# State-space long convolution per head with a top-1 gated expert layer

A Trainium2 kernel in raw Bass, and a series of changes to it. Each change is traced through the code, then its result is given.

The kernel loops over H heads; each step works on several heads at once, with later heads being prepared while earlier ones are finished. The gpsimd, scalar and vector engines build decay tables and split operands into high and low parts, and the tensor engine forms the convolution in `psY` from Toeplitz blocks `Thi`/`Tlo` and carried states. A kernel column goes through `kdram` and comes back skewed as `Traw`. Masked results go through a routed low-rank expert layer in `psZ` and `psO`, and `add` puts the input back before the rows are stored from `ost`. Each engine runs its own program, and only counted semaphores order them; many buffers have two or four slots chosen by `h.s2` or `h.s4`.

## The inputs

The reference program's inputs, by name, type and shape:

~~~text
x: float32 [128, 64, 1024]
itok_B_8_3872: int32 [128]
L0_cond_log_dt: float32 [64]
L0_cond_C: float32 [64, 64, 2]
L0_cond_log_A_real: float32 [64, 64]
L0_cond_A_imag: float32 [64, 64]
L0_cond_D: float32 [64]
L0_ffn_route_w: float32 [8, 1024]
L0_ffn_A: float32 [8, 16, 1024]
L0_ffn_Bw: float32 [8, 1024, 16]
~~~

## The kernel

This version passes the check below. Parts that the changes do not touch are left out, as marked.

~~~python
import concourse.bass as bass
import numpy as np
from concourse import mybir
from contextlib import ExitStack
F32 = mybir.dt.float32
F32R = mybir.dt.float32r
I32 = mybir.dt.int32
ALU = mybir.AluOpType
ACT = mybir.ActivationFunctionType
AX = mybir.AxisListType
P = 128
ROUND = 12582912.0
TURN = 6.283185
def conv_ffn_kernel(nc, x, lens, log_dt, Cw, log_A_real, A_imag, D, route_w, Aw, Bw, out):
    B, H, L = x.shape
    N = A_imag.shape[1]
    E, R, _ = Aw.shape
    ER = E * R
    NB = L // P
    NE = NB // 2
    Q = 2 * P
    NS = NE - 1
    NW = ER + E
    HALF = L // 2
# ... lines 25 to 27 left out
    with ctx:
        def sb(name, shape, dt=F32):
            return ctx.enter_context(nc.sbuf_tensor(name, shape, dt))
        def bank(name):
            return ctx.enter_context(nc.psum_tensor(name, [P, 512], F32))
        def sem(name):
            return ctx.enter_context(nc.semaphore(name))
# ... lines 35 to 55 left out
        V, VH, VL, RHO = range(4)
# ... lines 57 to 61 left out
        RHO_PARTS = [(0, H // 8), (H // 8, 3 * H // 8), (H // 2, H // 2)]
# ... lines 63 to 82 left out
        CA = sb("CA", [H, 2, N])
# ... lines 84 to 101 left out
        wave1 = sb("wave1", [P, Q])
        Grev = [sb(f"Grev{s}", [P, Q]) for s in range(2)]
        Ghi = [sb(f"Ghi{s}", [P, Q], F32R) for s in range(4)]
        Glo = [sb(f"Glo{s}", [P, Q], F32R) for s in range(4)]
        Mx = [sb(f"Mx{s}", [P, P + 1]) for s in range(2)]
        kcol = [sb(f"kcol{s}", [P, 2]) for s in range(2)]
        Bhi = [sb(f"Bhi{s}", [P, 2, P], F32R) for s in range(2)]
        Blo = [sb(f"Blo{s}", [P, 2, P], F32R) for s in range(2)]
        Traw = [sb(f"Traw{s}", [P, Q]) for s in range(2)]
        Thi = [sb(f"Thi{s}", [P, 2, P], F32R) for s in range(2)]
        Tlo = [sb(f"Tlo{s}", [P, 2, P], F32R) for s in range(2)]
        Sf = [sb(f"Sf{s}", [P, NS * P]) for s in range(2)]
        brought = sb("brought", [P, P])
        Shi = [sb(f"Shi{s}", [P, NS * P], F32R) for s in range(2)]
        Slo = [sb(f"Slo{s}", [P, NS * P], F32R) for s in range(2)]
        Y = sb("Y", [P, 2, NE, P])
# ... lines 118 to 123 left out
        wlo = [sb(f"wlo{s}", [P, P], F32R) for s in range(2)]
        ost = [sb(f"ost{s}", [P, L]) for s in range(2)]
        kdram = nc.dram_tensor("kdram", [2, P + Q], F32, kind="Internal").ap()
        psX = [bank("psXe"), bank("psXo")]
        psY = [bank("psYe"), bank("psYo")]
        psS = bank("psS")
        psZ = bank("psZ")
        psO = [bank("psO0"), bank("psO1")]
        psB = psO[0][:, :].rearrange("p (j w) -> p j w", j=2)[:, :, 0:P + 1]
        psWh = psZ[:, 256:256 + P]
        in_logs = sem("in_logs")
        in_par = sem("in_par")
        in_len = sem("in_len")
        in_D = sem("in_D")
        in_rw = sem("in_rw")
        in_A = sem("in_A")
        in_B = sem("in_B")
# ... lines 141 to 164 left out
        x_in = [sem(f"x_in{s}") for s in range(4)]
        k_out = [sem(f"k_out{s}") for s in range(2)]
        t_in = [sem(f"t_in{s}") for s in range(2)]
        o_out = [sem(f"o_out{s}") for s in range(2)]
        turns_done = sem("turns_done")
        whole_done = sem("whole_done")
# ... lines 171 to 175 left out
        grev_done = sem("grev_done")
        ghi_done = sem("ghi_done")
        glo_done = sem("glo_done")
        mx_done = sem("mx_done")
        b_mm = sem("b_mm")
        kcol_done = sem("kcol_done")
        bhi_done = sem("bhi_done")
        blo_done = sem("blo_done")
        thi_done = sem("thi_done")
        tlo_done = sem("tlo_done")
        xt_done = sem("xt_done")
        xhi_done = sem("xhi_done")
        xeven_done = sem("xeven_done")
        xlo_even = sem("xlo_even")
        xlo_odd = sem("xlo_odd")
        s_mm = sem("s_mm")
        s0_copied = sem("s0_copied")
# ... lines 193 to 202 left out
        gate_done = sem("gate_done")
        wh_done = sem("wh_done")
        wh_turned = sem("wh_turned")
        whi_done = sem("whi_done")
        wlo_done = sem("wlo_done")
        up_mm = sem("up_mm")
        added = sem("added")
        block = ctx.enter_context(nc.Block())
        class Head:
            def __init__(self, n):
                self.n = n
                self.half = n // 2
                self.quarter = n // 4
                self.s2 = n % 2
                self.s4 = n % 4
                self.there = 0 <= n < H
        def is_head(h, *numbers):
            return h.n in numbers
        def exponents(eng, start, n):
            heads = slice(start, start + n)
            eng.tensor_tensor(rho16[:, heads, :],
                              tab1[:, RHO, heads].rearrange("p (h a) -> p h a", a=1).to_broadcast([P, n, G16]),
                              grid16[:, :].rearrange("p (a g) -> p a g", a=1).to_broadcast([P, n, G16]),
                              ALU.mult).then_inc(rho_done, 1)
        def need(eng, s, count):
            if count > 0:
                eng.wait_ge(s, count)
        def run_steps(step):
            for i in range(H + 1):
                step(lambda d, i=i: Head(i + d))
        def col(t, h):
            return t[:, h.n:h.n + 1]
        def eo(t, j):
            return t[:, j, :]
        @block.sync
        def _(sp):
            sp.dma_start(logs[:, 0:N], log_A_real).then_inc(in_logs, 16)
            sp.dma_start(A_im[:, :], A_imag).then_inc(in_par, 16)
            sp.dma_start(C_nat[:, :, :], Cw).then_inc(in_par, 16)
            def head_rows(t, h):
                return bass.AP(t.tensor, h.n * L, [[H * L, P], [1, L]])
            def load_x(h):
                need(sp, added, (h.n - 3) * 2)
                sp.dma_start(xt[h.s4][:, :], head_rows(x, h)).then_inc(x_in[h.s4], 16)
            def turn_kernel(h):
                need(sp, thi_done, h.n - 1)
                need(sp, tlo_done, h.n - 1)
                need(sp, kcol_done, h.n * 2 + 2)
                with nc.allow_non_contiguous_dma(reason="a column of numbers"):
                    sp.dma_start(bass.AP(kdram.tensor, h.s2 * (P + Q), [[1, P], [P, 2], [1, 1]]),
                                 kcol[h.s2][:, :].rearrange("p (j a) -> p j a", a=1)).then_inc(k_out[h.s2], 16)
                need(sp, k_out[h.s2], h.half * 16 + 16)
                sp.dma_start(Traw[h.s2][:, :],
                             bass.AP(kdram.tensor, h.s2 * (P + Q), [[1, P], [1, Q]])
                             ).then_inc(t_in[h.s2], 16)
            def store_half(h, j):
                need(sp, added, h.n * 2 + j + 1)
                half = slice(j * 512, (j + 1) * 512)
                sp.dma_start(bass.AP(out.tensor, h.n * L + j * 512, [[H * L, P], [1, 512]]),
                             ost[h.s2][:, half]).then_inc(o_out[h.s2], 16)
            def store(h):
                need(sp, added, h.n * 2 + 2)
                sp.dma_start(head_rows(out, h), ost[h.s2][:, :]).then_inc(o_out[h.s2], 16)
            def step(head):
                if head(2).there:
                    load_x(head(2))
                    turn_kernel(head(2))
                if head(-1).there and not is_head(head(-1), H - 1):
                    store(head(-1))
            load_x(Head(0))
            sp.dma_start(A_nat[:, :], Aw.rearrange("e r d -> (e r) d")).then_inc(in_A, 16)
            sp.dma_start(route_nat[:, :], route_w).then_inc(in_rw, 16)
            sp.wait_ge(zero_row, 2)
            sp.dma_start(Dcol[P - 1:P, :], D.rearrange("(a h) -> a h", a=1)).then_inc(in_D, 16)
            for s in range(2):
                sp.dma_start(kdram[s:s + 1, Q:Q + P], zeros[:, :]).then_inc(pad_done, 16)
            with nc.allow_non_contiguous_dma(reason="expert rows of 16"):
                for e in range(E):
                    sp.dma_start(B_nat[:, :, e * R:(e + 1) * R],
                                 Bw[e].rearrange("(j p) r -> p j r", p=P)).then_inc(in_B, 16)
            sp.dma_start(lens_i[:, :], lens.partition_broadcast(P)).then_inc(in_len, 16)
            load_x(Head(1))
            sp.wait_ge(pad_done, 32)
            for n in range(2):
                turn_kernel(Head(n))
            run_steps(step)
            for j in range(2):
                store_half(Head(H - 1), j)
            for s in range(2):
                sp.wait_ge(o_out[s], 16 * (H // 2 + s))
                sp.wait_ge(k_out[s], 16 * (H // 2))
                sp.wait_ge(t_in[s], 16 * (H // 2))
        @block.gpsimd
        def _(pool):
            pool.memset(zeros[:, :], 0.0).then_inc(zero_row, 1)
            pool.memset(Dcol[:, :], 0.0).then_inc(zero_row, 1)
            pool.memset(ident[:, :], 0.0).then_inc(consts, 1)
            pool.memset(twin[:, :], 0.0).then_inc(consts, 1)
            pool.iota(egrid[:, :], pattern=[[-1, Q]], base=Q - 1, channel_multiplier=0,
# ... lines 302 to 308 left out
            pool.wait_ge(consts, 6)
            pool.affine_select(out=ident[:, :], in_=ident[:, :], compare_op=ALU.not_equal, fill=1.0,
                               base=0, pattern=[[-1, P]], channel_multiplier=1).then_inc(consts, 1)
            pool.affine_select(out=twin[:, :], in_=twin[:, :], compare_op=ALU.not_equal, fill=1.0,
# ... lines 313 to 321 left out
            def over(t):
                return t.rearrange("h (a n) -> h a n", a=1).to_broadcast([H, 2, N])
            pool.wait_ge(in_par, 32)
            pool.tensor_tensor(sq[:, 1, :], Ai, Ai, ALU.mult).then_inc(g_set, 1)
# ... lines 326 to 339 left out
            exponents(pool, *RHO_PARTS[2])
            def turn_parts(h):
                need(pool, whole_done, h.n + 1)
                need(pool, frac2_done, h.n - 1)
                pool.tensor_tensor(frac1[h.s2][:, :], whole[h.s2][:, :], turns_h[h.s2][:, :],
                                   ALU.subtract).then_inc(frac1_done, 1)
# ... lines 346 to 362 left out
            def g_lo(h):
                need(pool, ghi_done, h.n + 1)
                need(pool, y_mm, (h.n - 3) * 2)
                pool.tensor_tensor(Glo[h.s4][:, :], Grev[h.s2][:, ::-1], Ghi[h.s4][:, :].bitcast(F32),
                                   ALU.subtract).then_inc(glo_done, 1)
            def t_lo(h):
                need(pool, thi_done, h.n + 1)
                need(pool, y_mm, (h.n - 1) * 2)
                pool.tensor_tensor(Tlo[h.s2][:, :, :].rearrange("p a b -> p (a b)"), Traw[h.s2][:, ::-1],
                                   Thi[h.s2][:, :, :].rearrange("p a b -> p (a b)").bitcast(F32),
                                   ALU.subtract).then_inc(tlo_done, 1)
            def x_lo(h):
                need(pool, xeven_done, h.n + 1)
                need(pool, y_mm, (h.n - 1) * 2)
                pool.tensor_tensor(Xlo[h.s2][:, 0, :], xeven[:, :], Xhi[h.s2][:, 0, :].bitcast(F32),
                                   ALU.subtract).then_inc(xlo_even, 1)
            def s_lo(h):
                need(pool, shi_done, h.n + 1)
                need(pool, y_mm, (h.n - 1) * 2)
                pool.tensor_tensor(Slo[h.s2][:, :], Sf[h.s2][:, :], Shi[h.s2][:, :].bitcast(F32),
                                   ALU.subtract).then_inc(slo_done, 1)
            def step(head):
                if head(0).there and not is_head(head(0), 0):
                    s_lo(head(0))
                if head(1).there:
                    x_lo(head(1))
                if head(3).there:
                    g_table(head(3))
                if head(1).there:
                    t_lo(head(1))
                if head(3).there:
                    g_lo(head(3))
                if head(4).there:
                    turn_parts(head(4))
            first = [Head(n) for n in range(4)]
            turn_parts(first[0])
            x_lo(first[0])
            pool.wait_ge(mag_done, 2)
            g_table(first[0])
            turn_parts(first[1])
            g_table(first[1])
            g_lo(first[0])
            turn_parts(first[2])
            g_lo(first[1])
            t_lo(first[0])
            g_table(first[2])
            s_lo(first[0])
            turn_parts(first[3])
            g_lo(first[2])
            run_steps(step)
        @block.scalar
        def _(act):
            with nc.allow_non_contiguous_dma(reason="64 numbers"):
                act.dma_start(logs[:, N:N + 1], log_dt.rearrange("(h a) -> h a", a=1)).then_inc(in_logs, 16)
            act.wait_ge(cols_set, 2)
            act.activation(warm[:, :], quarter[:, :], ACT.Sin)
            def turns(h):
                need(act, frac1_done, h.n - 1)
                need(act, whole_done, h.n - 1)
                act.activation(turns_h[h.s2][:, :], egrid[:, :], ACT.Identity,
                               scale=col(tab1[:, VH, :], h), bias=quarter[:, :]).then_inc(turns_done, 1)
                act.activation(turns_t[h.s2][:, :], egrid[:, :], ACT.Identity,
                               scale=col(tab1[:, V, :], h), bias=quarter[:, :]).then_inc(turns_done, 1)
            def sines(h):
                need(act, frac_done, h.n + 1)
                need(act, wave1_done, h.n - 1)
                act.activation(wave[h.s2][:, :], fraction[h.s2][:, :], ACT.Sin, scale=TURN).then_inc(wave_done, 1)
            def g_hi(h):
                need(act, grev_done, h.n + 1)
                need(act, y_mm, (h.n - 3) * 2)
                act.activation(Ghi[h.s4][:, :], Grev[h.s2][:, ::-1], ACT.Copy).then_inc(ghi_done, 1)
            def m_matrix(h):
                need(act, b_mm, h.n - 1)
                for j, table in enumerate((M0, M1)):
                    act.activation(Mx[h.s2][:, j * N:(j + 1) * N], twin[:, j * N:(j + 1) * N], ACT.Copy,
                                   scale=col(tab2[:, table, :], h)).then_inc(mx_done, 1)
                act.activation(Mx[h.s2][:, P:P + 1], col(tab2[:, CK, :], h), ACT.Copy).then_inc(mx_done, 1)
            def b_hi(h):
                need(act, b_mm, h.n + 1)
                need(act, k_out[h.s2], h.half * 16)
                act.activation(kcol[h.s2][:, 0:1], psB[:, 0, P:P + 1], ACT.Copy).then_inc(kcol_done, 1)
                act.activation(kcol[h.s2][:, 1:2], psB[:, 1, P:P + 1], ACT.Identity,
                               bias=Dcol[:, h.n:h.n + 1]).then_inc(kcol_done, 1)
                need(act, s_mm, h.n - 1)
                act.activation(Bhi[h.s2][:, :, :], psB[:, :, 0:P], ACT.Copy).then_inc(bhi_done, 1)
            def t_hi(h):
                need(act, t_in[h.s2], h.half * 16 + 16)
                need(act, y_mm, (h.n - 1) * 2)
                act.activation(Thi[h.s2][:, :, :].rearrange("p a b -> p (a b)"), Traw[h.s2][:, ::-1],
                               ACT.Copy).then_inc(thi_done, 1)
            def x_hi(h, j):
                need(act, xt_done, h.n * 2 + j + 1)
                need(act, y_mm, (h.n - 1) * 2)
                act.activation(eo(Xhi[h.s2], j), psX[j][:, :], ACT.Copy).then_inc(xhi_done, 1)
            def x_even(h):
                need(act, xlo_even, h.n)
                act.activation(xeven[:, :], psX[0][:, :], ACT.Copy).then_inc(xeven_done, 1)
            def first_state(h):
                need(act, s_mm, h.n + 1)
                need(act, shi_done, h.n - 1)
                need(act, slo_done, h.n - 1)
                act.activation(Sf[h.s2][:, 0:P], psS[:, 0:P], ACT.Copy).then_inc(s0_copied, 1)
            def s_hi(h):
                need(act, s_carried, h.n * 2 + 2)
                need(act, y_mm, (h.n - 1) * 2)
                act.activation(Shi[h.s2][:, :], Sf[h.s2][:, :], ACT.Copy).then_inc(shi_done, 1)
            def w_hi(h):
                need(act, wh_turned, h.n + 1)
                need(act, up_mm, (h.n - 1) * 2)
                act.activation(whi[h.s2][:, :], psWh, ACT.Copy).then_inc(whi_done, 1)
            def step(head):
                if head(0).there and not is_head(head(0), 0):
                    first_state(head(0))
                if head(4).there:
                    turns(head(4))
                if head(3).there:
                    m_matrix(head(3))
                if head(1).there and not is_head(head(0), 0):
                    x_hi(head(1), 0)
                    x_hi(head(1), 1)
                if head(0).there and not is_head(head(0), 0):
                    s_hi(head(0))
                if head(1).there and not is_head(head(0), 0):
                    x_even(head(1))
                if head(2).there:
                    b_hi(head(2))
                if head(3).there:
                    sines(head(3))
                if head(1).there:
                    t_hi(head(1))
                if head(-1).there:
                    w_hi(head(-1))
                if head(3).there:
                    g_hi(head(3))
            first = [Head(n) for n in range(4)]
            x_hi(first[0], 0)
            x_hi(first[0], 1)
            x_even(first[0])
            act.wait_ge(tabs_turned, 1)
            act.activation(tab1[:, :, :], psY[0][:, 0:4 * H].rearrange("p (t h) -> p t h", h=H),
                           ACT.Copy).then_inc(tab_done, 1)
            act.wait_ge(phases_done, 1)
            act.activation(sine[:, :, :], phase[:, :, :], ACT.Sin, scale=TURN).then_inc(sines_done, 1)
# ... lines 506 to 514 left out
            act.activation(tab2[:, :, :], psY[1][:, 0:5 * H].rearrange("p (t h) -> p t h", h=H),
                           ACT.Copy).then_inc(tab_done, 1)
            act.wait_ge(tab_done, 2)
            m_matrix(first[0])
            turns(first[1])
            m_matrix(first[1])
            act.wait_ge(in_D, 16)
            b_hi(first[0])
            sines(first[1])
            turns(first[2])
            g_hi(first[0])
            b_hi(first[1])
            g_hi(first[1])
            for j in range(2):
                act.wait_ge(b_turned, j + 1)
                act.activation(Bw_hi[:, j * 512:(j + 1) * 512], psY[j][:, :],
                               ACT.Copy).then_inc(bhi_set, 1)
            t_hi(first[0])
            first_state(first[0])
# ... lines 534 to 538 left out
            turns(first[3])
            s_hi(first[0])
            g_hi(first[2])
            run_steps(step)
        @block.vector
        def _(dve):
            count = [0]
            def link(ins, but=0):
                count[0] += 1
                ins.then_inc(v_set, 1)
                dve.wait_ge(v_set, count[0] - but)
            TS, TT, STT = dve.tensor_scalar, dve.tensor_tensor, dve.scalar_tensor_tensor
            LOG2E, LN2_HI, LN2_LO = 1.4426950408889634, 0.693359375, -2.12194440e-4
            TAYLOR = (1 / 720, 1 / 120, 1 / 24, 1 / 6, 0.5, 1.0)
            def horner(p, r, c):
                return STT(p, p, c, r, ALU.add, ALU.mult)
            v, k, r, p, t = (ex[:, j, 0:N + 1] for j in range(5))
            dve.memset(quarter[0:N, :], -0.25).then_inc(cols_set, 1)
            dve.memset(quarter[N:P, :], 0.0).then_inc(cols_set, 1)
            dve.wait_ge(in_logs, 32)
            link(TS(v, logs[:, :], 88.0, -87.0, ALU.min, ALU.max))
            link(TS(k, v, LOG2E, ROUND, ALU.mult, ALU.add))
            link(TS(k, k, ROUND, None, ALU.subtract))
# ... lines 562 to 619 left out
            link(TS(t.bitcast(I32), t.bitcast(I32), 23, None, ALU.logical_shift_left), 1)
            TS(phase[:, :, :], phase[:, :, :], 0.5, -0.5, ALU.min, ALU.max).then_inc(phases_done, 1)
            dve.wait_ge(v_set, count[0])
            link(STT(er[:, :], p, 1.0, t, ALU.add, ALU.mult), 1)
# ... lines 624 to 631 left out
            def over(t):
                return t.rearrange("h (a n) -> h a n", a=1).to_broadcast([H, 2, N])
            def whole_turns(h):
                need(dve, turns_done, h.n * 2 + 2)
                need(dve, frac1_done, h.n - 1)
                dve.tensor_scalar(whole[h.s2][:, :], turns_t[h.s2][:, :], ROUND, ROUND,
                                  ALU.add, ALU.subtract).then_inc(whole_done, 1)
            def fractions(h):
                need(dve, frac1_done, h.n + 1)
                need(dve, frac_done, h.n)
                dve.scalar_tensor_tensor(frac2[:, :], egrid[:, :], col(tab1[:, VL, :], h), frac1[h.s2][:, :],
                                         ALU.mult, ALU.add).then_inc(frac2_done, 1)
            def clamp(h):
                need(dve, frac2_done, h.n + 1)
                need(dve, wave_done, h.n - 1)
                dve.tensor_scalar(fraction[h.s2][:, :], frac2[:, :], -0.5, 0.5,
                                  ALU.max, ALU.min).then_inc(frac_done, 1)
            def x_lo(h):
                need(dve, xhi_done, h.n * 2 + 2)
                need(dve, y_mm, (h.n - 1) * 2)
                dve.tensor_tensor(eo(Xlo[h.s2], 1), psX[1][:, :], eo(Xhi[h.s2], 1).bitcast(F32),
                                  ALU.subtract).then_inc(xlo_odd, 1)
            def largest(h):
                need(dve, z_mm, h.n + 1)
                need(dve, gate_done, h.n)
                dve.reduce_max(top[:, :], psZ[:, 0:E], axis=AX.X).then_inc(top_done, 1)
            def first_largest(h):
                need(dve, top_done, h.n + 1)
                dve.scalar_tensor_tensor(rank[:, :], psZ[:, 0:E], top[:, :], desc[:, :],
                                         ALU.is_equal, ALU.mult).then_inc(rank_done, 1)
            def first_best(h):
                need(dve, rank_done, h.n + 1)
                dve.reduce_max(best[:, :], rank[:, :], axis=AX.X).then_inc(best_done, 1)
            def gates(h):
                need(dve, best_done, h.n + 1)
                need(dve, wh_done, h.n)
                dve.tensor_scalar(gate[:, :], rank[:, :], best[:, :], top[:, :],
                                  ALU.is_equal, ALU.mult).then_inc(gate_done, 1)
            def gated(h):
                need(dve, gate_done, h.n + 1)
                need(dve, wh_turned, h.n)
                dve.tensor_tensor(wh[:, :].rearrange("p (e r) -> p e r", r=R),
                                  psZ[:, E:NW].rearrange("p (e r) -> p e r", r=R),
                                  gate[:, :].rearrange("p (e a) -> p e a", a=1)
                                  .to_broadcast([P, E, R]), ALU.mult).then_inc(wh_done, 1)
            def carry(h):
                need(dve, s0_copied, h.n + 1)
                for j in range(NS - 1):
                    need(dve, s_carried, h.n * 2 + j)
                    old, new = slice(j * P, (j + 1) * P), slice((j + 1) * P, (j + 2) * P)
                    for to, fr in ((slice(0, N), slice(N, P)), (slice(N, P), slice(0, N))):
                        dve.scalar_tensor_tensor(brought[to, :], Sf[h.s2][fr, old],
                                                 tab2[fr, BR, h.n:h.n + 1], psS[to, new],
                                                 ALU.mult, ALU.add).then_inc(brought_done, 1)
                    need(dve, brought_done, h.n * 4 + j * 2 + 2)
                    dve.scalar_tensor_tensor(Sf[h.s2][:, new], Sf[h.s2][:, old], col(tab2[:, LR, :], h),
                                             brought[:, :], ALU.mult, ALU.add).then_inc(s_carried, 1)
            def b_lo(h):
                need(dve, bhi_done, h.n + 1)
                need(dve, s_mm, h.n - 1)
                dve.tensor_tensor(Blo[h.s2][:, :, :], psB[:, :, 0:P], Bhi[h.s2][:, :, :].bitcast(F32),
                                  ALU.subtract).then_inc(blo_done, 1)
            def w_lo(h):
                need(dve, whi_done, h.n + 1)
                need(dve, up_mm, (h.n - 1) * 2)
                dve.tensor_tensor(wlo[h.s2][:, :], psWh, whi[h.s2][:, :].bitcast(F32),
                                  ALU.subtract).then_inc(wlo_done, 1)
            def cut(h, j):
                need(dve, y_mm, h.n * 2 + j + 1)
                need(dve, z_mm, h.n)
                dve.tensor_tensor(Y[:, j, :, :].rearrange("p a b -> p (a b)"), psY[j][:, :],
                                  mask[:, j, :, :].rearrange("p a b -> p (a b)"),
                                  ALU.mult).then_inc(y_masked, 1)
            def add(h, j):
                need(dve, up_mm, h.n * 2 + j + 1)
                need(dve, x_in[h.s4], h.quarter * 16 + 16)
                need(dve, o_out[h.s2], h.half * 16)
                half = slice(j * 512, (j + 1) * 512)
                dve.tensor_tensor(ost[h.s2][:, half], psO[j][:, :], xt[h.s4][:, half],
                                  ALU.add).then_inc(added, 1)
            def step(head):
                if head(0).there:
                    carry(head(0))
                if is_head(head(0), 0):
                    whole_turns(head(3))
                    x_lo(head(1))
                if head(-1).there:
                    largest(head(-1))
                if head(3).there:
                    fractions(head(3))
                if head(-1).there:
                    first_largest(head(-1))
                if head(3).there:
                    clamp(head(3))
                if head(-1).there:
                    first_best(head(-1))
                    gates(head(-1))
                    gated(head(-1))
                if head(1).there and not is_head(head(0), 0):
                    x_lo(head(1))
                if head(2).there:
                    b_lo(head(2))
                if head(-1).there:
                    w_lo(head(-1))
                if head(4).there:
                    whole_turns(head(4))
                if head(0).there:
                    cut(head(0), 0)
                    cut(head(0), 1)
                if head(-1).there:
                    add(head(-1), 0)
                    add(head(-1), 1)
            first = [Head(n) for n in range(4)]
            dve.wait_ge(v_set, count[0])
            dve.wait_ge(sines_done, 2)
            link(TT(Lm1[:, 1, :], e1, sine[:, 0, :], ALU.mult), 1)
            link(STT(cm1[:, :, :], sine_half[:, :, :], -2.0, sine_half[:, :, :], ALU.mult, ALU.mult), 1)
            link(TT(pack2[:, BR, 0, :], sine[:, 1, :], e256, ALU.mult), 1)
            link(TT(em1[:, :], e1, cm1[:, 0, :], ALU.mult), 1)
            link(STT(pack2[:, LR, 0, :], cm1[:, 1, :], 1.0, e256, ALU.add, ALU.mult), 1)
            link(STT(Lm1[:, 0, :], e1, -1.0, em1[:, :], ALU.add, ALU.add), 1)
            whole_turns(first[0])
            dve.wait_ge(ca_set, 1)
            link(TT(prod[:, 1, :, :], CA[:, :, :], over(Lm1[:, 1, :]), ALU.mult), 1)
# ... lines 756 to 768 left out
            TS(pack2[:, M1, 1, :], pack2[:, M0, 0, :], -1.0, None, ALU.mult).then_inc(pack2_done, 1)
            whole_turns(first[1])
            x_lo(first[0])
            fractions(first[1])
            clamp(first[1])
            dve.wait_ge(w_turned, 1)
            dve.tensor_copy(Wt[:, 0:4, E:NW], psZ[:, :].rearrange("p (c w) -> p c w", w=P)).then_inc(w_done, 1)
            dve.tensor_copy(Wt[:, 4:8, E:NW], psO[1][:, :].rearrange("p (c w) -> p c w", w=P)).then_inc(w_done, 1)
            dve.tensor_copy(Wt[:, :, 0:E], psS[:, 0:NB * E].rearrange("p (c w) -> p c w", w=E)).then_inc(w_done, 1)
            b_lo(first[0])
            whole_turns(first[2])
            dve.wait_ge(in_len, 16)
            link(dve.tensor_copy(lens_f[:, :], lens_i[:, :]))
# ... lines 782 to 793 left out
            run_steps(step)
        @block.tensor
        def _(pe):
            def three(dst, pairs, first, last):
                n = 3 * len(pairs)
                i = 0
                for (ah, al), (bh, bl) in pairs:
                    for a, b in ((ah, bh), (ah, bl), (al, bh)):
                        mm = pe.matmul(dst, a, b, start=first and i == 0, stop=last and i == n - 1,
                                       skip_group_check=True)
                        i += 1
                return mm
            def turn_x(h, j):
                need(pe, x_in[h.s4], h.quarter * 16 + 16)
                need(pe, *((xlo_odd, h.n) if j else (xeven_done, h.n)))
                for c in range(NE):
                    at = (2 * c + j) * P
                    last = pe.transpose(psX[j][:, c * P:(c + 1) * P], xt[h.s4][:, at:at + P], ident[:, :])
                last.then_inc(xt_done, 1)
            def project(h, j):
                need(pe, y_masked, h.n * 2 + j + 1)
                if j == 0:
                    need(pe, wlo_done, h.n)
                for c in range(NE):
                    last = pe.matmul(psZ[:, 0:NW], Y[:, j, c, :], Wt[:, 2 * c + j, :],
                                     start=(j == 0 and c == 0), stop=(j == 1 and c == NE - 1),
                                     skip_group_check=True)
                if j == 1:
                    last.then_inc(z_mm, 1)
            def bring(h):
                need(pe, xhi_done, h.n * 2 + 2)
                need(pe, xlo_even, h.n + 1)
                need(pe, xlo_odd, h.n + 1)
                need(pe, bhi_done, h.n + 1)
                need(pe, blo_done, h.n + 1)
                need(pe, s_carried, h.n * 2)
                w = NS * P
                three(psS[:, 0:w],
                      [((Bhi[h.s2][:, j, :], Blo[h.s2][:, j, :]), (Xhi[h.s2][:, j, 0:w], Xlo[h.s2][:, j, 0:w]))
                       for j in range(2)], True, True).then_inc(s_mm, 1)
            def inputs(h):
                need(pe, added, (h.n - 3) * 2 - 1)
                need(pe, blo_done, h.n)
                need(pe, mx_done, h.n * 3 + 3)
                need(pe, grev_done, h.n + 1)
                for j in range(2):
                    last = pe.matmul(psB[:, j, :], Grev[h.s2][:, j * P:(j + 1) * P],
                                     Mx[h.s2][:, :], start=True, stop=True, skip_group_check=True)
                last.then_inc(b_mm, 1)
            def within(h, j):
                need(pe, thi_done, h.n + 1)
                need(pe, tlo_done, h.n + 1)
                T = [(Thi[h.s2][:, j, :], Tlo[h.s2][:, j, :]) for j in range(2)]
                X = [(Xhi[h.s2][:, j, :], Xlo[h.s2][:, j, :]) for j in range(2)]
                if is_head(h, 0):
                    pe.wait_ge(blo_set, j + 1)
                need(pe, y_masked, h.n * 2 - 1 + j)
                three(psY[j][:, :], [(T[0], X[j])] + [(T[1], X[0])] * j, True, False)
            def from_states(h):
                need(pe, shi_done, h.n + 1)
                need(pe, slo_done, h.n + 1)
                need(pe, glo_done, h.n + 1)
                for j in range(2):
                    G = tuple(g[h.s4][:, j * P:(j + 1) * P] for g in (Ghi, Glo))
                    three(psY[j][:, P:512], [(G, (Shi[h.s2][:, :], Slo[h.s2][:, :]))],
                          False, True).then_inc(y_mm, 1)
            def turn_wh(h):
                need(pe, wh_done, h.n + 1)
                need(pe, wlo_done, h.n)
                pe.transpose(psWh, wh[:, :], ident[:, :]).then_inc(wh_turned, 1)
            def up(h, ahead):
                need(pe, whi_done, h.n + 1)
                need(pe, wlo_done, h.n + 1)
                if ahead.there:
                    need(pe, blo_done, ahead.n + 1)
                for j in range(2):
                    need(pe, added, h.n * 2 - 1 + j)
                    half = slice(j * 512, (j + 1) * 512)
                    three(psO[j][:, :], [((whi[h.s2][:, :], wlo[h.s2][:, :]),
                                          (Bw_hi[:, half], Bw_lo[:, half]))],
                          True, True).then_inc(up_mm, 1)
            def step(head):
                if head(0).there:
                    bring(head(0))
                if head(-1).there:
                    project(head(-1), 0)
                    project(head(-1), 1)
                if head(1).there:
                    turn_x(head(1), 0)
                    turn_x(head(1), 1)
                if head(2).there and not is_head(head(0), 0):
                    inputs(head(2))
                if head(0).there:
                    within(head(0), 0)
                    within(head(0), 1)
                if is_head(head(0), 0):
                    inputs(head(2))
                if head(-1).there:
                    turn_wh(head(-1))
                if head(0).there:
                    from_states(head(0))
                if head(-1).there:
                    up(head(-1), head(2))
            def turn_tables(pack, bank_, n):
                for t in range(n):
                    last = pe.transpose(bank_[:, t * H:(t + 1) * H],
                                        pack[:, t, :, :].rearrange("h a n -> h (a n)"), ident[0:H, 0:H])
                last.then_inc(tabs_turned, 1)
            first = [Head(n) for n in range(2)]
            pe.wait_ge(consts, 10)
            turn_x(first[0], 0)
# ... lines 905 to 909 left out
            for c in range(NB):
                cols = slice((c % 4) * P, (c % 4 + 1) * P)
                pe.transpose((psO[1] if c // 4 else psZ)[:, cols], A_nat[:, c * P:(c + 1) * P], ident[:, :])
            for c in range(NB):
                last = pe.transpose(psS[:, c * E:(c + 1) * E], route_nat[:, c * P:(c + 1) * P],
                                    ident[0:E, 0:E])
            last.then_inc(w_turned, 1)
            pe.wait_ge(pack2_done, 2)
            turn_tables(pack2, psY[1], 5)
            inputs(first[0])
            pe.wait_ge(in_B, 16 * E)
            for c in range(NB):
                cols = slice((c % 4) * P, (c % 4 + 1) * P)
                if c % 4 == 0:
                    pe.wait_ge(tab_done, c // 4 + 1)
                last = pe.transpose(psY[c // 4][:, cols], B_nat[:, c, :], ident[:, :])
                if c % 4 == 3:
                    last.then_inc(b_turned, 1)
            inputs(first[1])
            pe.wait_ge(w_done, 3)
            run_steps(step)
_INS = ['x', 'itok_B_8_3872', 'L0_cond_log_dt', 'L0_cond_C', 'L0_cond_log_A_real', 'L0_cond_A_imag',
        'L0_cond_D', 'L0_ffn_route_w', 'L0_ffn_A', 'L0_ffn_Bw']
def kernel(**inputs):
    import numpy as _np
    import concourse.bacc as _bacc
# ... lines 936 to 939 left out
    for name in _INS:
        a = _np.ascontiguousarray(inputs[name])
        arrays[f"in_{name}_dram"] = a
        args.append(nc.dram_tensor(f"in_{name}_dram", a.shape, _mybir.dt.from_np(a.dtype), kind="ExternalInput").ap())
    shape = inputs['x'].shape
    args.append(nc.dram_tensor("out_0_dram", shape, _mybir.dt.float32, kind="ExternalOutput").ap())
    conv_ffn_kernel(nc, *args)
    r = _run(nc, [arrays], core_ids=[0])
    return r.results[0]["out_0_dram"]
~~~

## The check

Each version is built for the chip and then run in the instruction-level simulator with its race detector on. The run must end, and the outputs must be finite and agree with the reference within bounds. A version can fail by a data race (a PSUM bank conflict among them), a semaphore race, a deadlock, NaN or inf, wrong values, a read of memory that it has not written, or a refusal by the build. The simulator fills memory that was never written with NaN and refuses most reads of bytes that still belong to an earlier tile.

## Change 1, to the kernel above

~~~diff
--- before.py
+++ after.py
@@ -457,6 +457,10 @@
             def x_even(h):
                 need(act, xlo_even, h.n)
                 act.activation(xeven[:, :], psX[0][:, :], ACT.Copy).then_inc(xeven_done, 1)
+            def store(h):
+                need(act, added, h.n * 2 + 2)
+                act.dma_start(bass.AP(out.tensor, h.n * L, [[H * L, P], [1, L]]),
+                              ost[h.s2][:, :]).then_inc(o_out[h.s2], 16)
             def first_state(h):
                 need(act, s_mm, h.n + 1)
                 need(act, shi_done, h.n - 1)
@@ -477,6 +481,8 @@
                     turns(head(4))
                 if head(3).there:
                     m_matrix(head(3))
+                if head(-2).there:
+                    store(head(-2))
                 if head(1).there and not is_head(head(0), 0):
                     x_hi(head(1), 0)
                     x_hi(head(1), 1)
~~~

The change adds a `store` function on the scalar queue that sends `ost` to `out` for `head(-2)`, while the sync queue keeps its own `store`. Two things are to be checked: whether the `o_out` count that `add` awaits still means that every transfer reading `ost[h.s2]` has finished, and whether each row of `out` is written by one transfer or by transfers that are ordered.

`add` awaits `need(dve, o_out[h.s2], h.half * 16)`, so for head 2 it asks for 16 on `o_out[0]`. In the kernel above only head 0's single transfer adds those 16. Now two transfers read `ost[0]` for head 0 and each adds 16. The count of 16 can come from one of them, or from parts of both, while the other still reads. It no longer means that all reads have ended.

On the sync queue `store(head(-1))` sends head 0 at i = 1; on the scalar queue `store(head(-2))` sends it at i = 2. Both start at `h.n * L` with `[[H * L, P], [1, L]]`, and both wait only for `added` to reach 2. Neither awaits `o_out`. The Trainium skill's page "DMA: Bandwidth & Descriptors" gives a waited completion semaphore as the order that a kernel author has between DMAs, so two writes of head 0's rows are unordered.

This is met before the fault on `ost[0]`: `add` for head 2 needs `w_hi` for head 2, which the scalar queue reaches at i = 3, after that `store`.

Verdict: it fails with a data race.

Result: the version failed with a data race.

~~~text
RaceCondition: Single-core race (core 0)
WRITE(out_0_dram) without proper synchronization with prior op WRITE(out_0_dram) that updates o_out0 to 16, but this WRITE only waited on o_out0 >= 0. Both are SDMA packets (numbered per (queue, engine) ring, over the whole run, in the order their producers registered them): prior is packets on HWDGE queue of SP (qSPDynamicHW) engines 0,1,2,3,4,5,6,7,8,9,10,11,12,13,14,15 (#29 on engine 0); current is packets on HWDGE queue of Activation (qActDynamicHW) engines 0,1,2,3,4,5,6,7,8,9,10,11,12,13,14,15 (#1 on engine 0): different DMA queues, and nothing but a waited semaphore orders packets across [cut]
[cut]
~~~

## Change 2, to the kernel above

This one passes the check and is taken as given; some later changes start from it.

~~~diff
--- before.py
+++ after.py
@@ -105,6 +105,7 @@
         Glo = [sb(f"Glo{s}", [P, Q], F32R) for s in range(4)]
         Mx = [sb(f"Mx{s}", [P, P + 1]) for s in range(2)]
         kcol = [sb(f"kcol{s}", [P, 2]) for s in range(2)]
+        krow = [sb(f"krow{s}", [2, P]) for s in range(2)]
         Bhi = [sb(f"Bhi{s}", [P, 2, P], F32R) for s in range(2)]
         Blo = [sb(f"Blo{s}", [P, 2, P], F32R) for s in range(2)]
         Traw = [sb(f"Traw{s}", [P, Q]) for s in range(2)]
@@ -131,6 +132,8 @@
         psO = [bank("psO0"), bank("psO1")]
         psB = psO[0][:, :].rearrange("p (j w) -> p j w", j=2)[:, :, 0:P + 1]
         psWh = psZ[:, 256:256 + P]
+        def psK(h):
+            return psX[h.n][0:2, 0:P] if h.n < 2 else psZ[0:2, 384:384 + P]
         in_logs = sem("in_logs")
         in_par = sem("in_par")
         in_len = sem("in_len")
@@ -179,6 +182,8 @@
         mx_done = sem("mx_done")
         b_mm = sem("b_mm")
         kcol_done = sem("kcol_done")
+        k_turned = sem("k_turned")
+        krow_done = sem("krow_done")
         bhi_done = sem("bhi_done")
         blo_done = sem("blo_done")
         thi_done = sem("thi_done")
~~~

## Change 3, on top of change 2

~~~diff
--- before.py
+++ after.py
@@ -249,13 +249,14 @@
             def load_x(h):
                 need(sp, added, (h.n - 3) * 2)
                 sp.dma_start(xt[h.s4][:, :], head_rows(x, h)).then_inc(x_in[h.s4], 16)
-            def turn_kernel(h):
+            def write_kernel(h):
+                need(sp, krow_done, h.n + 1)
+                need(sp, t_in[h.s2], h.half * 16)
+                sp.dma_start(bass.AP(kdram.tensor, h.s2 * (P + Q), [[P, 2], [1, P]]),
+                             krow[h.s2][:, :]).then_inc(k_out[h.s2], 16)
+            def skew_kernel(h):
                 need(sp, thi_done, h.n - 1)
                 need(sp, tlo_done, h.n - 1)
-                need(sp, kcol_done, h.n * 2 + 2)
-                with nc.allow_non_contiguous_dma(reason="a column of numbers"):
-                    sp.dma_start(bass.AP(kdram.tensor, h.s2 * (P + Q), [[1, P], [P, 2], [1, 1]]),
-                                 kcol[h.s2][:, :].rearrange("p (j a) -> p j a", a=1)).then_inc(k_out[h.s2], 16)
                 need(sp, k_out[h.s2], h.half * 16 + 16)
                 sp.dma_start(Traw[h.s2][:, :],
                              bass.AP(kdram.tensor, h.s2 * (P + Q), [[1, P], [1, Q]])
@@ -271,7 +272,8 @@
             def step(head):
                 if head(2).there:
                     load_x(head(2))
-                    turn_kernel(head(2))
+                    write_kernel(head(2))
+                    skew_kernel(head(2))
                 if head(-1).there and not is_head(head(-1), H - 1):
                     store(head(-1))
             load_x(Head(0))
@@ -289,7 +291,8 @@
             load_x(Head(1))
             sp.wait_ge(pad_done, 32)
             for n in range(2):
-                turn_kernel(Head(n))
+                write_kernel(Head(n))
+                skew_kernel(Head(n))
             run_steps(step)
             for j in range(2):
                 store_half(Head(H - 1), j)
@@ -444,12 +447,16 @@
                 act.activation(Mx[h.s2][:, P:P + 1], col(tab2[:, CK, :], h), ACT.Copy).then_inc(mx_done, 1)
             def b_hi(h):
                 need(act, b_mm, h.n + 1)
-                need(act, k_out[h.s2], h.half * 16)
+                need(act, k_turned, h.n - 1)
                 act.activation(kcol[h.s2][:, 0:1], psB[:, 0, P:P + 1], ACT.Copy).then_inc(kcol_done, 1)
                 act.activation(kcol[h.s2][:, 1:2], psB[:, 1, P:P + 1], ACT.Identity,
                                bias=Dcol[:, h.n:h.n + 1]).then_inc(kcol_done, 1)
                 need(act, s_mm, h.n - 1)
                 act.activation(Bhi[h.s2][:, :, :], psB[:, :, 0:P], ACT.Copy).then_inc(bhi_done, 1)
+            def k_row(h):
+                need(act, k_turned, h.n + 1)
+                need(act, k_out[h.s2], h.half * 16)
+                act.activation(krow[h.s2][:, :], psK(h), ACT.Copy).then_inc(krow_done, 1)
             def t_hi(h):
                 need(act, t_in[h.s2], h.half * 16 + 16)
                 need(act, y_mm, (h.n - 1) * 2)
@@ -493,6 +500,8 @@
                     b_hi(head(2))
                 if head(3).there:
                     sines(head(3))
+                if head(2).there:
+                    k_row(head(2))
                 if head(1).there:
                     t_hi(head(1))
                 if head(-1).there:
@@ -525,10 +534,12 @@
             m_matrix(first[1])
             act.wait_ge(in_D, 16)
             b_hi(first[0])
+            k_row(first[0])
             sines(first[1])
             turns(first[2])
             g_hi(first[0])
             b_hi(first[1])
+            k_row(first[1])
             g_hi(first[1])
             for j in range(2):
                 act.wait_ge(b_turned, j + 1)
@@ -811,6 +822,8 @@
             def turn_x(h, j):
                 need(pe, x_in[h.s4], h.quarter * 16 + 16)
                 need(pe, *((xlo_odd, h.n) if j else (xeven_done, h.n)))
+                if is_head(h, 1):
+                    pe.wait_ge(krow_done, j + 1)
                 for c in range(NE):
                     at = (2 * c + j) * P
                     last = pe.transpose(psX[j][:, c * P:(c + 1) * P], xt[h.s4][:, at:at + P], ident[:, :])
@@ -819,6 +832,7 @@
                 need(pe, y_masked, h.n * 2 + j + 1)
                 if j == 0:
                     need(pe, wlo_done, h.n)
+                    need(pe, krow_done, min(h.n + 3, H))
                 for c in range(NE):
                     last = pe.matmul(psZ[:, 0:NW], Y[:, j, c, :], Wt[:, 2 * c + j, :],
                                      start=(j == 0 and c == 0), stop=(j == 1 and c == NE - 1),
@@ -845,6 +859,14 @@
                     last = pe.matmul(psB[:, j, :], Grev[h.s2][:, j * P:(j + 1) * P],
                                      Mx[h.s2][:, :], start=True, stop=True, skip_group_check=True)
                 last.then_inc(b_mm, 1)
+            def turn_k(h):
+                need(pe, kcol_done, h.n * 2 + 2)
+                need(pe, krow_done, h.n)
+                if h.n < 2:
+                    need(pe, *((xlo_odd, 1) if h.n else (xeven_done, 1)))
+                need(pe, wh_done, h.n - 2)
+                need(pe, wlo_done, h.n - 3)
+                pe.transpose(psK(h), kcol[h.s2][:, :], ident[:, :]).then_inc(k_turned, 1)
             def within(h, j):
                 need(pe, thi_done, h.n + 1)
                 need(pe, tlo_done, h.n + 1)
@@ -893,6 +915,8 @@
                     within(head(0), 1)
                 if is_head(head(0), 0):
                     inputs(head(2))
+                if head(2).there:
+                    turn_k(head(2))
                 if head(-1).there:
                     turn_wh(head(-1))
                 if head(0).there:
@@ -922,6 +946,7 @@
             pe.wait_ge(pack2_done, 2)
             turn_tables(pack2, psY[1], 5)
             inputs(first[0])
+            turn_k(first[0])
             pe.wait_ge(in_B, 16 * E)
             for c in range(NB):
                 cols = slice((c % 4) * P, (c % 4 + 1) * P)
@@ -931,6 +956,7 @@
                 if c % 4 == 3:
                     last.then_inc(b_turned, 1)
             inputs(first[1])
+            turn_k(first[1])
             pe.wait_ge(w_done, 3)
             run_steps(step)
 _INS = ['x', 'itok_B_8_3872', 'L0_cond_log_dt', 'L0_cond_C', 'L0_cond_log_A_real', 'L0_cond_A_imag',
~~~

The change transposes `kcol` on the tensor engine into `psK`, copies it to `krow`, and writes `kdram` from there as two contiguous rows. Two things are to be checked: whether `k_row`'s read of `psK` in `psZ` is ordered against `turn_wh`'s write to the same bank, and whether `write_kernel` overwrites a `kdram` row only after `skew_kernel`'s earlier read of it has finished.

At i = 1 the tensor engine issues `turn_k(head(2))` for head 3 and then `turn_wh(head(-1))` for head 0. The first writes `psZ[0:2, 384:384 + P]`, the second `psWh`, which is `psZ[:, 256:256 + P]`. The columns differ, but `psZ` is one bank and both use partitions 0 and 1.

`k_row` for head 3 waits for `k_turned` at 4 and `k_out[1]` at 16; the latter belongs to head 1's write. `turn_wh` for head 0 waits for `wh_done` at 1, which `turn_k` has already awaited, and its `wlo_done` count is 0. So `turn_wh` may write just as `k_turned` lets the scalar engine read. `k_row` names no `wh_turned`, and `turn_wh` names no `krow_done`. The Trainium skill's page "PSUM — Partial Sum Buffer" says two engines in one bank and quadrant collide even at different addresses. Nothing separates this pair.

`write_kernel` waits for `t_in[h.s2]` at `h.half * 16`: for head 2 that is 16, added only by head 0's `skew_kernel` read. The `kdram` row is safe, but the bank is not.

Verdict: it fails with a data race.

Result: the version failed with a data race.

~~~text
PsumBankConflict: PSUM bank conflict (core 0): Activation READ(psZ) and the earlier PE WRITE(psZ) both use PSUM bank 5, partitions 0-31, and nothing orders them: the earlier instruction is PE instruction #114 and engine Activation is only synchronized with PE instructions through #113. Two engines may not access one 2048-byte PSUM bank within the same 32-partition quadrant at the same time, reads included and whether or not their bytes overlap (here partitions 0-127 on PE and 0-1 on Activation): the bank is one single-ported RAM per partition and the hardware does not arbitrate. On trn2 the NEFF runs to completion and NRT reports TRAINIUM_NC_ERROR_TYPE_PSUM_COLLISION (NRT_EXEC_COMPLETED_WITH_ERR, code 1004), a colliding read can return corrupted data and a colliding Activation or DVE write is mostly dropped; measured for every pairing of a PE write, an Activation read or write and a DVE read or write in one block, clean across quadrants and across banks. Order the two with a semaphore wait, or put them on different banks. (neuron-cc's scheduler fences such pairs, in a pass concourse does not run; Tile serializes the accesses to each PSUM bank.)
[cut]
~~~

## Change 4, on top of change 2

~~~diff
--- before.py
+++ after.py
@@ -249,13 +249,14 @@
             def load_x(h):
                 need(sp, added, (h.n - 3) * 2)
                 sp.dma_start(xt[h.s4][:, :], head_rows(x, h)).then_inc(x_in[h.s4], 16)
-            def turn_kernel(h):
+            def write_kernel(h):
+                need(sp, krow_done, h.n + 1)
+                need(sp, t_in[h.s2], h.half * 16)
+                sp.dma_start(bass.AP(kdram.tensor, h.s2 * (P + Q), [[P, 2], [1, P]]),
+                             krow[h.s2][:, :]).then_inc(k_out[h.s2], 16)
+            def skew_kernel(h):
                 need(sp, thi_done, h.n - 1)
                 need(sp, tlo_done, h.n - 1)
-                need(sp, kcol_done, h.n * 2 + 2)
-                with nc.allow_non_contiguous_dma(reason="a column of numbers"):
-                    sp.dma_start(bass.AP(kdram.tensor, h.s2 * (P + Q), [[1, P], [P, 2], [1, 1]]),
-                                 kcol[h.s2][:, :].rearrange("p (j a) -> p j a", a=1)).then_inc(k_out[h.s2], 16)
                 need(sp, k_out[h.s2], h.half * 16 + 16)
                 sp.dma_start(Traw[h.s2][:, :],
                              bass.AP(kdram.tensor, h.s2 * (P + Q), [[1, P], [1, Q]])
@@ -271,7 +272,8 @@
             def step(head):
                 if head(2).there:
                     load_x(head(2))
-                    turn_kernel(head(2))
+                    write_kernel(head(2))
+                    skew_kernel(head(2))
                 if head(-1).there and not is_head(head(-1), H - 1):
                     store(head(-1))
             load_x(Head(0))
@@ -289,7 +291,8 @@
             load_x(Head(1))
             sp.wait_ge(pad_done, 32)
             for n in range(2):
-                turn_kernel(Head(n))
+                write_kernel(Head(n))
+                skew_kernel(Head(n))
             run_steps(step)
             for j in range(2):
                 store_half(Head(H - 1), j)
@@ -444,12 +447,17 @@
                 act.activation(Mx[h.s2][:, P:P + 1], col(tab2[:, CK, :], h), ACT.Copy).then_inc(mx_done, 1)
             def b_hi(h):
                 need(act, b_mm, h.n + 1)
-                need(act, k_out[h.s2], h.half * 16)
+                need(act, k_turned, h.n - 1)
                 act.activation(kcol[h.s2][:, 0:1], psB[:, 0, P:P + 1], ACT.Copy).then_inc(kcol_done, 1)
                 act.activation(kcol[h.s2][:, 1:2], psB[:, 1, P:P + 1], ACT.Identity,
                                bias=Dcol[:, h.n:h.n + 1]).then_inc(kcol_done, 1)
                 need(act, s_mm, h.n - 1)
                 act.activation(Bhi[h.s2][:, :, :], psB[:, :, 0:P], ACT.Copy).then_inc(bhi_done, 1)
+            def k_row(h):
+                need(act, k_turned, h.n + 1)
+                need(act, wh_turned, h.n - 2)
+                need(act, k_out[h.s2], h.half * 16)
+                act.activation(krow[h.s2][:, :], psK(h), ACT.Copy).then_inc(krow_done, 1)
             def t_hi(h):
                 need(act, t_in[h.s2], h.half * 16 + 16)
                 need(act, y_mm, (h.n - 1) * 2)
@@ -493,6 +501,8 @@
                     b_hi(head(2))
                 if head(3).there:
                     sines(head(3))
+                if head(2).there:
+                    k_row(head(2))
                 if head(1).there:
                     t_hi(head(1))
                 if head(-1).there:
@@ -525,10 +535,12 @@
             m_matrix(first[1])
             act.wait_ge(in_D, 16)
             b_hi(first[0])
+            k_row(first[0])
             sines(first[1])
             turns(first[2])
             g_hi(first[0])
             b_hi(first[1])
+            k_row(first[1])
             g_hi(first[1])
             for j in range(2):
                 act.wait_ge(b_turned, j + 1)
@@ -811,6 +823,8 @@
             def turn_x(h, j):
                 need(pe, x_in[h.s4], h.quarter * 16 + 16)
                 need(pe, *((xlo_odd, h.n) if j else (xeven_done, h.n)))
+                if is_head(h, 1):
+                    pe.wait_ge(krow_done, j + 1)
                 for c in range(NE):
                     at = (2 * c + j) * P
                     last = pe.transpose(psX[j][:, c * P:(c + 1) * P], xt[h.s4][:, at:at + P], ident[:, :])
@@ -819,6 +833,7 @@
                 need(pe, y_masked, h.n * 2 + j + 1)
                 if j == 0:
                     need(pe, wlo_done, h.n)
+                    need(pe, krow_done, min(h.n + 3, H))
                 for c in range(NE):
                     last = pe.matmul(psZ[:, 0:NW], Y[:, j, c, :], Wt[:, 2 * c + j, :],
                                      start=(j == 0 and c == 0), stop=(j == 1 and c == NE - 1),
@@ -845,6 +860,14 @@
                     last = pe.matmul(psB[:, j, :], Grev[h.s2][:, j * P:(j + 1) * P],
                                      Mx[h.s2][:, :], start=True, stop=True, skip_group_check=True)
                 last.then_inc(b_mm, 1)
+            def turn_k(h):
+                need(pe, kcol_done, h.n * 2 + 2)
+                need(pe, krow_done, h.n)
+                if h.n < 2:
+                    need(pe, *((xlo_odd, 1) if h.n else (xeven_done, 1)))
+                need(pe, wh_done, h.n - 2)
+                need(pe, wlo_done, h.n - 3)
+                pe.transpose(psK(h), kcol[h.s2][:, :], ident[:, :]).then_inc(k_turned, 1)
             def within(h, j):
                 need(pe, thi_done, h.n + 1)
                 need(pe, tlo_done, h.n + 1)
@@ -893,6 +916,8 @@
                     within(head(0), 1)
                 if is_head(head(0), 0):
                     inputs(head(2))
+                if head(2).there:
+                    turn_k(head(2))
                 if head(-1).there:
                     turn_wh(head(-1))
                 if head(0).there:
@@ -922,6 +947,7 @@
             pe.wait_ge(pack2_done, 2)
             turn_tables(pack2, psY[1], 5)
             inputs(first[0])
+            turn_k(first[0])
             pe.wait_ge(in_B, 16 * E)
             for c in range(NB):
                 cols = slice((c % 4) * P, (c % 4 + 1) * P)
@@ -931,6 +957,7 @@
                 if c % 4 == 3:
                     last.then_inc(b_turned, 1)
             inputs(first[1])
+            turn_k(first[1])
             pe.wait_ge(w_done, 3)
             run_steps(step)
 _INS = ['x', 'itok_B_8_3872', 'L0_cond_log_dt', 'L0_cond_C', 'L0_cond_log_A_real', 'L0_cond_A_imag',
~~~

The change routes the kernel column through `turn_k`, `psK` and `krow` into contiguous `kdram` rows, with `k_row` waiting on `k_turned`, `wh_turned` and `k_out`. Two things are to be checked: whether `k_row`'s wait on `wh_turned` separates its read of `psZ` from `turn_wh` without closing a cycle of waits, and whether `turn_k` and `project` overwrite `psZ` only after its earlier readers finish.

At step i `k_row` handles head i+2 and waits for `wh_turned` at i, the end of `turn_wh` for head i-1. The tensor engine's next write to `psZ` is `project` for head i, which awaits `krow_done` at `min(h.n + 3, H)`, so no tensor write to `psZ` meets the read. On the vector engine `gated` for head i-1 has ended before `turn_wh`, and `w_lo` follows `w_hi`, which stands behind `k_row`. `turn_wh` needs `gated` for head i-1, which needs `project` for head i-1, which needs the previous `k_row`. From the scalar queue's own step i this chain needs `first_state`, through `carry`, and `b_hi`, through `kcol_done`. Both stand ahead of `k_row`, so no circle closes. At i = 0 the count is 0 and no `turn_wh` runs.

`turn_k` for head h awaits `krow_done` at h, `wh_done` at h-2 and `wlo_done` at h-3: the previous `k_row`, `gated` for head h-3 and `w_lo` for head h-4 have read. `project` for head h awaits `wlo_done` at h; `w_lo` itself followed `w_hi` through `whi_done`. Heads 0 and 1 use `psX`, entered after `xeven_done` or `xlo_odd` at 1 and released to `turn_x` by `krow_done` at j + 1. Every earlier reader has ended.

Verdict: it passes the check.

Result: the version passed the check.

## Change 5, on top of change 4

~~~diff
--- before.py
+++ after.py
@@ -266,16 +266,11 @@
                 half = slice(j * 512, (j + 1) * 512)
                 sp.dma_start(bass.AP(out.tensor, h.n * L + j * 512, [[H * L, P], [1, 512]]),
                              ost[h.s2][:, half]).then_inc(o_out[h.s2], 16)
-            def store(h):
-                need(sp, added, h.n * 2 + 2)
-                sp.dma_start(head_rows(out, h), ost[h.s2][:, :]).then_inc(o_out[h.s2], 16)
             def step(head):
                 if head(2).there:
                     load_x(head(2))
                     write_kernel(head(2))
                     skew_kernel(head(2))
-                if head(-1).there and not is_head(head(-1), H - 1):
-                    store(head(-1))
             load_x(Head(0))
             sp.dma_start(A_nat[:, :], Aw.rearrange("e r d -> (e r) d")).then_inc(in_A, 16)
             sp.dma_start(route_nat[:, :], route_w).then_inc(in_rw, 16)
@@ -470,6 +465,10 @@
             def x_even(h):
                 need(act, xlo_even, h.n)
                 act.activation(xeven[:, :], psX[0][:, :], ACT.Copy).then_inc(xeven_done, 1)
+            def store(h):
+                need(act, added, h.n * 2 + 2)
+                act.dma_start(bass.AP(out.tensor, h.n * L, [[H * L, P], [1, L]]),
+                              ost[h.s2][:, :]).then_inc(o_out[h.s2], 16)
             def first_state(h):
                 need(act, s_mm, h.n + 1)
                 need(act, shi_done, h.n - 1)
@@ -490,6 +489,8 @@
                     turns(head(4))
                 if head(3).there:
                     m_matrix(head(3))
+                if head(-2).there:
+                    store(head(-2))
                 if head(1).there and not is_head(head(0), 0):
                     x_hi(head(1), 0)
                     x_hi(head(1), 1)
~~~

The change moves `store` from the sync queue to the scalar queue, where it runs for `head(-2)`, and leaves the last head to `store_half`. Two things are to be checked: whether `store`'s wait on `added` and `add`'s wait on `o_out` protect `ost` without a cycle, and whether every head is stored exactly once so that the final `o_out` counts are reached.

At step i the scalar queue's `store` takes head i-2 and waits for `added` at 2(i-2)+2, reached by `add` for head i-2 in the vector engine's step i-1. That `add` needs `up` for head i-2, in the tensor engine's step i-1, which needs `w_hi`, `w_lo` and `b_lo` of step i-1. It also awaits `o_out[h.s2]` at `h.half * 16`, the store of head i-4, issued in the scalar queue's step i-2. No wait points at the scalar queue's step i, so no circle closes. `ost` is filled before its transfer reads it, and refilled only after that transfer's 16 have arrived.

`run_steps` goes from i = 0 to H, so `head(-2)` covers heads 0 to H-2 once each. The sync queue keeps only `store_half` for head H-1, in two disjoint halves. `o_out[0]` collects H/2 transfers. `o_out[1]` collects H/2 - 1 whole ones and two halves, H/2 + 1 in all. Both equal the awaited `16 * (H // 2 + s)`, and no element of `out` is written twice.

Verdict: it passes the check.

Result: the version passed the check.

## Change 6, on top of change 4

~~~diff
--- before.py
+++ after.py
@@ -823,8 +823,6 @@
             def turn_x(h, j):
                 need(pe, x_in[h.s4], h.quarter * 16 + 16)
                 need(pe, *((xlo_odd, h.n) if j else (xeven_done, h.n)))
-                if is_head(h, 1):
-                    pe.wait_ge(krow_done, j + 1)
                 for c in range(NE):
                     at = (2 * c + j) * P
                     last = pe.transpose(psX[j][:, c * P:(c + 1) * P], xt[h.s4][:, at:at + P], ident[:, :])
@@ -833,7 +831,6 @@
                 need(pe, y_masked, h.n * 2 + j + 1)
                 if j == 0:
                     need(pe, wlo_done, h.n)
-                    need(pe, krow_done, min(h.n + 3, H))
                 for c in range(NE):
                     last = pe.matmul(psZ[:, 0:NW], Y[:, j, c, :], Wt[:, 2 * c + j, :],
                                      start=(j == 0 and c == 0), stop=(j == 1 and c == NE - 1),
~~~

The change removes the tensor engine's waits on `krow_done` from `turn_x` and from `project`. Two things are to be checked: whether the remaining waits order `k_row`'s read of `psK` in `psX[1]` before `turn_x` for head 1 overwrites that bank, and whether they order `k_row`'s reads of `psZ` before `project` writes it, for head 0 as for later heads.

`psK` for head 1 is `psX[1][0:2, 0:P]`. `turn_k(first[1])` fills it and `k_row(first[1])` reads it. At i = 0 `turn_x(head(1), 1)` writes `psX[1]` from column 0. It waits for `x_in[1]` at 16 and `xlo_odd` at 1; the latter comes from `x_lo(first[0])`, which `turn_k(first[1])` had already awaited. Of the scalar queue the tensor engine has seen `krow_done` at 1 and `kcol_done` at 4. That fourth count is the second `kcol` copy in `b_hi(first[1])`; the `Bhi` copy and then `k_row(first[1])` come after it. So `psX[0]` is covered by `krow_done` at 1, but the write to `psX[1]` is not ordered after the read, on the same partitions 0 and 1.

`project` for head i, i at least 1, awaits `wlo_done` at i, hence `w_hi` for head i-1, which stands behind `k_row` for head i+2 on the in-order scalar queue. For head 0 that count is 0, and `y_masked` at 1 reaches only `b_hi` for head 2, ahead of its `k_row`. That second gap opens at i = 1, after `turn_x` at i = 0 has already collided.

Verdict: it fails with a data race.

Result: the version failed with a data race.

~~~text
PsumBankConflict: PSUM bank conflict (core 0): PE WRITE(psXo) and the earlier Activation READ(psXo) both use PSUM bank 1, partitions 0-31, and nothing orders them: the earlier instruction is Activation instruction #34 and engine PE is only synchronized with Activation instructions through #32. Two engines may not access one 2048-byte PSUM bank within the same 32-partition quadrant at the same time, reads included and whether or not their bytes overlap (here partitions 0-1 on Activation and 0-127 on PE): the bank is one single-ported RAM per partition and the hardware does not arbitrate. On trn2 the NEFF runs to completion and NRT reports TRAINIUM_NC_ERROR_TYPE_PSUM_COLLISION (NRT_EXEC_COMPLETED_WITH_ERR, code 1004), a colliding read can return corrupted data and a colliding Activation or DVE write is mostly dropped; measured for every pairing of a PE write, an Activation read or write and a DVE read or write in one block, clean across quadrants and across banks. Order the two with a semaphore wait, or put them on different banks. (neuron-cc's scheduler fences such pairs, in a pass concourse does not run; Tile serializes the accesses to each PSUM bank.)
[cut]
~~~

## Change 7, on top of change 4

~~~diff
--- before.py
+++ after.py
@@ -233,7 +233,7 @@
             if count > 0:
                 eng.wait_ge(s, count)
         def run_steps(step):
-            for i in range(H + 1):
+            for i in range(H + 2):
                 step(lambda d, i=i: Head(i + d))
         def col(t, h):
             return t[:, h.n:h.n + 1]
@@ -266,16 +266,11 @@
                 half = slice(j * 512, (j + 1) * 512)
                 sp.dma_start(bass.AP(out.tensor, h.n * L + j * 512, [[H * L, P], [1, 512]]),
                              ost[h.s2][:, half]).then_inc(o_out[h.s2], 16)
-            def store(h):
-                need(sp, added, h.n * 2 + 2)
-                sp.dma_start(head_rows(out, h), ost[h.s2][:, :]).then_inc(o_out[h.s2], 16)
             def step(head):
                 if head(2).there:
                     load_x(head(2))
                     write_kernel(head(2))
                     skew_kernel(head(2))
-                if head(-1).there and not is_head(head(-1), H - 1):
-                    store(head(-1))
             load_x(Head(0))
             sp.dma_start(A_nat[:, :], Aw.rearrange("e r d -> (e r) d")).then_inc(in_A, 16)
             sp.dma_start(route_nat[:, :], route_w).then_inc(in_rw, 16)
@@ -390,6 +385,8 @@
                 pool.tensor_tensor(Slo[h.s2][:, :], Sf[h.s2][:, :], Shi[h.s2][:, :].bitcast(F32),
                                    ALU.subtract).then_inc(slo_done, 1)
             def step(head):
+                if head(3).there and not is_head(head(0), 0):
+                    turn_parts(head(3))
                 if head(0).there and not is_head(head(0), 0):
                     s_lo(head(0))
                 if head(1).there:
@@ -400,8 +397,6 @@
                     t_lo(head(1))
                 if head(3).there:
                     g_lo(head(3))
-                if head(4).there:
-                    turn_parts(head(4))
             first = [Head(n) for n in range(4)]
             turn_parts(first[0])
             x_lo(first[0])
@@ -470,6 +465,10 @@
             def x_even(h):
                 need(act, xlo_even, h.n)
                 act.activation(xeven[:, :], psX[0][:, :], ACT.Copy).then_inc(xeven_done, 1)
+            def store(h):
+                need(act, added, h.n * 2 + 2)
+                act.dma_start(bass.AP(out.tensor, h.n * L, [[H * L, P], [1, L]]),
+                              ost[h.s2][:, :]).then_inc(o_out[h.s2], 16)
             def first_state(h):
                 need(act, s_mm, h.n + 1)
                 need(act, shi_done, h.n - 1)
@@ -490,12 +489,13 @@
                     turns(head(4))
                 if head(3).there:
                     m_matrix(head(3))
+                if head(-3).there:
+                    store(head(-3))
+                if head(0).there and not is_head(head(0), 0):
+                    s_hi(head(0))
                 if head(1).there and not is_head(head(0), 0):
                     x_hi(head(1), 0)
                     x_hi(head(1), 1)
-                if head(0).there and not is_head(head(0), 0):
-                    s_hi(head(0))
-                if head(1).there and not is_head(head(0), 0):
                     x_even(head(1))
                 if head(2).there:
                     b_hi(head(2))
@@ -503,10 +503,10 @@
                     sines(head(3))
                 if head(2).there:
                     k_row(head(2))
+                if head(-1).there:
+                    w_hi(head(-1))
                 if head(1).there:
                     t_hi(head(1))
-                if head(-1).there:
-                    w_hi(head(-1))
                 if head(3).there:
                     g_hi(head(3))
             first = [Head(n) for n in range(4)]
@@ -727,11 +727,16 @@
                 dve.tensor_tensor(ost[h.s2][:, half], psO[j][:, :], xt[h.s4][:, half],
                                   ALU.add).then_inc(added, 1)
             def step(head):
+                if head(3).there and not is_head(head(0), 0):
+                    whole_turns(head(3))
                 if head(0).there:
                     carry(head(0))
                 if is_head(head(0), 0):
                     whole_turns(head(3))
                     x_lo(head(1))
+                if head(-2).there:
+                    add(head(-2), 0)
+                    add(head(-2), 1)
                 if head(-1).there:
                     largest(head(-1))
                 if head(3).there:
@@ -750,14 +755,9 @@
                     b_lo(head(2))
                 if head(-1).there:
                     w_lo(head(-1))
-                if head(4).there:
-                    whole_turns(head(4))
                 if head(0).there:
                     cut(head(0), 0)
                     cut(head(0), 1)
-                if head(-1).there:
-                    add(head(-1), 0)
-                    add(head(-1), 1)
             first = [Head(n) for n in range(4)]
             dve.wait_ge(v_set, count[0])
             dve.wait_ge(sines_done, 2)
@@ -903,6 +903,8 @@
             def step(head):
                 if head(0).there:
                     bring(head(0))
+                if head(-2).there:
+                    up(head(-2), head(1))
                 if head(-1).there:
                     project(head(-1), 0)
                     project(head(-1), 1)
@@ -922,8 +924,6 @@
                     turn_wh(head(-1))
                 if head(0).there:
                     from_states(head(0))
-                if head(-1).there:
-                    up(head(-1), head(2))
             def turn_tables(pack, bank_, n):
                 for t in range(n):
                     last = pe.transpose(bank_[:, t * H:(t + 1) * H],
~~~

The change runs `up` and `add` one step later, moves `store` to the scalar queue for `head(-3)`, adds a step, and reorders work on four engines. Two things are to be checked: whether the `added` and `blo_done` waits keep `inputs` and `up` from overwriting live data in `psO[0]`, and whether the reordered steps leave no cycle among waits on `added`, `o_out` and `up_mm`.

At step i the tensor engine runs `up` for head i-2 with `ahead` i+1, later `inputs` for head i+2; both write `psO[0]`. `up` awaits `blo_done` at i+2, so `b_lo` for head i+1 has read `psB`, and `b_hi` before it through `bhi_done`. It also awaits `added` at 2i-5, `add(h, 0)` for head i-3. `inputs` awaits `added` at (i+2-3)*2-1 = 2i-3, exactly `add(h, 0)` for head i-2. Each write follows the last read, and `b_hi` for head i+2 follows `inputs` through `b_mm`. Where `ahead` is absent, no `psB` user remains.

`up` needs `w_hi`, `w_lo`, `b_lo` and `add` of step i-1 only. In the vector engine's step i, `add` stands behind `whole_turns` and `carry`. `whole_turns` for head i+3 needs `turns` of scalar step i-1 and an older `turn_parts`. `carry` needs `first_state`, which opens the scalar step and is fed by `bring`, ahead of `up`. `add` awaits the store of head i-4, issued in scalar step i-1, which awaited vector step i-2. `inputs` then awaits an `add` whose `up` is already issued. `load_x` for head i+2 awaits `add` for head i-2 too, and its rows are first needed in tensor step i+1. `w_hi` and `w_lo` for head i-1 await `up` for head i-3, issued in tensor step i-1. None of these waits closes a circle, and H + 2 steps let `head(-3)` reach H-2.

Verdict: it passes the check.

Result: the version passed the check.
